# A change to a kernel

A Trainium2 kernel in raw Bass. Each change is traced through the code before it is run; then its result is given, and at the end why.

## The inputs

The reference program's inputs, by name, type and shape:

~~~text
L0_attn_hidden_states: float32 [1, 2048, 512]
L0_attn_q_w: float32 [512, 512]
L0_attn_q_b: float32 [512]
L0_attn_k_w: float32 [512, 512]
L0_attn_k_b: float32 [512]
L0_attn_v_w: float32 [512, 512]
L0_attn_v_b: float32 [512]
L0_attn_o_w: float32 [512, 512]
L0_attn_o_b: float32 [512]
L0_ffn_sw1: float32 [256, 512]
L0_ffn_swg: float32 [256, 512]
L0_ffn_sw2: float32 [512, 256]
L0_ffn_rw1: float32 [16, 256, 128]
L0_ffn_rwg: float32 [16, 256, 128]
L0_ffn_rw2: float32 [16, 128, 256]
L0_ffn_Wg: float32 [16, 512]
L0_ffn_Wdown: float32 [128, 512]
L0_ffn_Wup: float32 [512, 128]
L0_ffn_biases: float32 [16]
L1_attn_w_qkv: float32 [512, 1536]
L1_attn_w_out: float32 [512, 512]
L1_attn_q_gamma: float32 [32]
L1_attn_k_gamma: float32 [32]
L1_ffn_w_router: float32 [512]
L1_ffn_wq: float32 [512, 2048]
L1_ffn_bq: float32 [2048]
L1_ffn_wk: float32 [512, 1024]
L1_ffn_bk: float32 [1024]
L1_ffn_wv: float32 [512, 1024]
L1_ffn_bv: float32 [1024]
L1_ffn_wo: float32 [2048, 512]
L1_ffn_w_gate: float32 [512, 2048]
L1_ffn_w_up: float32 [512, 2048]
L1_ffn_w_down: float32 [2048, 512]
L1_ffn_ln1_w: float32 [512]
L1_ffn_ln2_w: float32 [512]
~~~

## The kernel

This version passes the check below. Parts that the changes do not touch are left out, as marked.

~~~python
from contextlib import ExitStack
import numpy as np
import concourse.bass as bass
from concourse import mybir
P = 128
F32 = mybir.dt.float32
F32R = mybir.dt.float32r
BF16 = mybir.dt.bfloat16
U32 = mybir.dt.uint32
I32 = mybir.dt.int32
ALU = mybir.AluOpType
ACT = mybir.ActivationFunctionType
AX = mybir.AxisListType.X
T = 2048
D = 512
NT = T // P
NC = D // P
TB = 512
NB = T // TB
BT = TB // P
BANK = 512
LN_EPS = 1e-5
RMS_EPS = 1e-6
NEG = -1e30
H0, HD = 16, 32
# ... lines 26 to 32 left out
def raw(ap):
    return ap.bitcast(F32)
class Chain:
    def __init__(self, eng, sem):
        self.eng, self.sem, self.n = eng, sem, 0
    def done(self, ins):
        self.n += 1
        ins.then_inc(self.sem, 1)
        self.eng.wait_ge(self.sem, self.n)
def mm3(pe, out, parts, start=True, stop=True, **kw):
    last = None
    for n, ((ah, al), (bh, bl)) in enumerate(parts):
        end = n == len(parts) - 1
        pe.matmul(out, ah, bh, start=start and n == 0, stop=False, **kw)
        pe.matmul(out, ah, bl, start=False, stop=False, **kw)
        last = pe.matmul(out, al, bh, start=False, stop=stop and end, **kw)
    return last
def mm32(pe, out, parts, start=True, stop=True, **kw):
    last = None
    for n, (a, b) in enumerate(parts):
        last = pe.matmul(out, a, b, start=start and n == 0, stop=stop and n == len(parts) - 1, **kw)
# ... lines 54 to 98 left out
class SplitWeights:
    def __init__(self, G, M, tag, jobs, cols=1024, ring=2, stage=None, first=0, held=0):
        self.ring, self.first, self.held = ring, first, held
        self.w_in = [G.sem(f"{tag}w_in{n}") for n in range(ring)]
        self.w_hi, self.w_lo = G.sem(tag + "w_hi"), G.sem(tag + "w_lo")
        self.pieces, self.upto = [], []
        for hi, lo, src in jobs:
            chunks, n = src.shape[1], src.shape[2]
            step = max(1, min(chunks, cols // n))
            for c in range(0, chunks, step):
                part = slice(c * n, (c + step) * n)
# ... lines 110 to 112 left out
    def at(self, n):
        return self.stage[:, (n + self.first) % self.ring, 0:self.pieces[n][0].shape[1]]
    def load(self, queue, first=0, end=None):
        for n in range(first, len(self.pieces) if end is None else end):
            src = self.pieces[n][2]
            if n >= self.ring:
                queue.wait_ge(self.w_lo, n - self.ring + 1)
            queue.dma_start(self.at(n).rearrange("p (c n) -> p c n", c=src.shape[1]), src
                            ).then_inc(self.w_in[n % self.ring], 16)
    def high(self, act, first=0, end=None):
        for n in range(first, len(self.pieces) if end is None else end):
            hi = self.pieces[n][0]
            if n >= self.held:
                act.wait_ge(self.w_in[n % self.ring], 16 * ((n - self.held) // self.ring + 1))
            act.activation(hi, self.at(n), ACT.Copy).then_inc(self.w_hi, 1)
    def low(self, dve, first=0, end=None):
        for n in range(first, len(self.pieces) if end is None else end):
            hi, lo = self.pieces[n][:2]
            dve.wait_ge(self.w_hi, n + 1)
            dve.tensor_tensor(lo, self.at(n), raw(hi), ALU.subtract).then_inc(self.w_lo, 1)
    def ready(self, pe, job):
        pe.wait_ge(self.w_lo, self.upto[job])
def stage_keys(nc, G, I, S, weights):
# ... lines 136 to 139 left out
    k_mm, v_mm, kx_ready, e_ready, r_ready = (G.sem("kv_" + n) for n in ("k_mm", "v_mm", "kx", "e", "r"))
# ... lines 141 to 144 left out
    G.wt_out = G.sem("kv_wtout")
# ... lines 146 to 151 left out
    with ExitStack() as stack:
# ... lines 153 to 172 left out
        def x(t, c):
            cols = slice(t * P, (t + 1) * P)
            return xTh[:, c, cols], xTl[:, c, cols]
# ... lines 176 to 201 left out
        def _(pe):
            def transposes(t):
                pe.wait_ge(xn_ready, t + 1)
                if t >= 2:
                    pe.wait_ge(lo_ready, t - 1)
                for c in range(NC):
                    last = pe.transpose(pss[XT[t % 2]][:, c * P:(c + 1) * P],
                                        xn[:, t % RING, c * P:(c + 1) * P], G.ident[:, :])
                last.then_inc(xt_ready, 1)
            def keys(t):
                if t >= 2:
                    pe.wait_ge(kx_ready, t - 1)
                pe.wait_ge(lo_ready, t + 1)
                mm3(pe, pss[K[t % 2]], [(x(t, c), w("k", c)) for c in range(NC)]).then_inc(k_mm, 1)
            def values(t):
                if t >= 1:
                    pe.wait_ge(v_ready, t)
                mm3(pe, pss[V], [(x(t, c), w("v", c)) for c in range(NC)]).then_inc(v_mm, 1)
# ... lines 220 to 268 left out
        def _(act):
            def root(g):
                act.wait_ge(var_ready, g + 1)
                act.activation(sd[:, g * BT:(g + 1) * BT], ve[:, g * BT:(g + 1) * BT], ACT.Sqrt).then_inc(sd_ready, 1)
# ... lines 273 to 279 left out
            def high(t):
                act.wait_ge(xt_ready, t + 1)
                act.activation(xTh[:, :, t * P:(t + 1) * P], turned(t), ACT.Copy).then_inc(hi_ready, 1)
# ... lines 283 to 328 left out
        def _(dve):
# ... lines 330 to 346 left out
            def low(t):
                dve.wait_ge(hi_ready, t + 1)
                cols = slice(t * P, (t + 1) * P)
                dve.tensor_tensor(xTl[:, :, cols], turned(t), raw(xTh[:, :, cols]), ALU.subtract).then_inc(lo_ready, 1)
# ... lines 351 to 415 left out
        G.sum_of = sum_of
def wait(eng, sem, value):
    if not isinstance(value, int) or value > 0:
        eng.wait_ge(sem, value)
# ... lines 420 to 424 left out
def stage_experts(nc, G, I, S):
    xl_mm, xl_hi, xl_lo = (G.sem("ex_" + n) for n in ("xl_mm", "xl_hi", "xl_lo"))
    w_in, wb_in = ([G.sem(f"ex_{n}{k}") for k in range(2)] for n in ("w_in", "wb_in"))
    w_hi, w_lo, g_mm, u_mm, rw_done = (G.sem("ex_" + n) for n in ("w_hi", "w_lo", "g_mm", "u_mm", "rw"))
    t_done, h_done, hh_done, hl_done, down_done = (G.sem("ex_" + n) for n in ("t", "h", "hh", "hl", "down"))
# ... lines 430 to 434 left out
    with ExitStack() as stack:
# ... lines 436 to 438 left out
        queries = SplitWeights(G, M, "atw_", [(G.wqh[:, :], G.wql[:, :], I["qT"].rearrange("(c p) n -> p c n", p=P))],
# ... lines 440 to 447 left out
        G.acc = acc
# ... lines 449 to 454 left out
        def _(sp):
            def load(e, par, early):
                if not early:
                    sp.wait_ge(w_lo, e - 1)
                sp.dma_start(ws[:, par, :], I["ew"][bass.ds(e, 1), :, :].rearrange("a p n -> (a p) n")
                             ).then_inc(w_in[par], 16)
                if not early:
                    sp.wait_ge(rw_done, (e - 1) * U)
                sp.dma_start(wb[:, par, :], S.wscr[bass.ds(e, 1), :].rearrange("a n -> (a n)").partition_broadcast(P)
                             ).then_inc(wb_in[par], 16)
# ... lines 465 to 518 left out
        def _(act):
# ... lines 520 to 532 left out
            def high(i, k):
                n = i * 2 * U + k
                act.wait_ge(h_done, n + 1)
                wait(act, down_done, n - RING + 1)
                act.activation(hh[:, k % RING, :], h[:, k % RING, :], ACT.Copy).then_inc(hh_done, 1)
# ... lines 538 to 554 left out
        def _(pool):
# ... lines 556 to 559 left out
            def low(i, k):
                n = i * 2 * U + k
                pool.wait_ge(hh_done, n + 1)
                wait(pool, down_done, n - RING + 1)
                pool.tensor_tensor(hl[:, k % RING, :], h[:, k % RING, :], raw(hh[:, k % RING, :]), ALU.subtract
                                   ).then_inc(hl_done, 1)
# ... lines 566 to 610 left out
def stage_attend0(nc, G, I):
# ... lines 612 to 614 left out
    G.u_mm = G.sem("o0_u_mm")
    acc_hi, acc_lo = G.sem("at_acc_hi"), G.sem("at_acc_lo")
    with ExitStack() as stack:
        M = Memory(nc, stack, "at_")
        qh, ql = G.wqh, G.wql
        weights = SplitWeights(G, M, "o0s_", [
            (h[:, :], l[:, :], I[n + "T"].rearrange("(c p) n -> p c n", p=P))
            for n, (h, l) in (("sw1", G.sw["sw1"]), ("swg", G.sw["swg"]), ("o", (qh, ql)))], cols=D)
# ... lines 623 to 639 left out
        def _(pe):
            def queries(b, groups):
                cols = slice(b * TB, (b + 1) * TB)
                for g in groups:
                    n = b * NC + g
                    wait(pe, e_done, n - 1)
                    wait(pe, r_done, n - 1)
                    mm3(pe, G.ps[4 + n % 2][:, :], [((qh[:, c * D + g * P:c * D + (g + 1) * P], ql[:, c * D + g * P:c * D + (g + 1) * P]),
                                                 (G.xTh[:, c, cols], G.xTl[:, c, cols])) for c in range(NC)]).then_inc(q_mm, 1)
# ... lines 649 to 774 left out
def stage_output0(nc, G, I, S):
    names = ("r", "t", "h", "hh", "hl", "ath", "atl", "o_mm", "x1")
    r_done, t_done, h_done, hh_done, hl_done, ath_done, atl_done, o_mm, x1_done = (G.sem("o0_" + n) for n in names)
# ... lines 778 to 787 left out
    with ExitStack() as stack:
# ... lines 789 to 795 left out
        weights = SplitWeights(G, M, "o0w_", jobs, cols=D, ring=NC, stage=G.stage)
# ... lines 797 to 884 left out
        def _(pe):
# ... lines 886 to 898 left out
            def output(t):
# ... lines 900 to 906 left out
                rows = slice(k * P, (k + 1) * P)
# ... lines 908 to 910 left out
                mm3(pe, G.ps[4 + t % 2][:, :], parts).then_inc(o_mm, 1)
            def transposes(t):
                pe.wait_ge(xn_ready, t + 1)
                if t < 2:
                    pe.wait_ge(h_done, 3)
                wait(pe, lo_ready, t - 1)
                for c in range(NC):
                    last = pe.transpose(G.ps[6 + t % 2][:, c * P:(c + 1) * P], xn[:, t % RING, c * P:(c + 1) * P],
                                        G.ident[:, :])
                last.then_inc(xt_ready, 1)
# ... lines 921 to 940 left out
            def queries(t):
                pe.wait_ge(lo_ready, t + 1)
                weights.ready(pe, 2)
                if t == 0:
                    pe.wait_ge(h_done, 2 * NB)
                else:
                    pe.wait_ge(row_sb, NB - 1)
                mm3(pe, G.ps[2 * t], [((G.xTh[:, c, t * P:(t + 1) * P], G.xTl[:, c, t * P:(t + 1) * P]),
                                       (G.qw[:, 0, c * D:(c + 1) * D], G.qw[:, 1, c * D:(c + 1) * D]))
                                      for c in range(NC)]).then_inc(q_mm, 1)
# ... lines 951 to 970 left out
        def _(act):
            def rectified(n):
                act.wait_ge(u_mm, 2 * n + 1)
                wait(act, hl_done, n - 1)
# ... lines 975 to 977 left out
            def highs(n):
# ... lines 979 to 981 left out
                act.activation(hsh[:, b % 2, half, :], r[n % 2], ACT.Copy).then_inc(hh_done, 1)
# ... lines 983 to 996 left out
            def high(t):
                act.wait_ge(xt_ready, t + 1)
                act.activation(G.xTh[:, :, t * P:(t + 1) * P], G.ps[6 + t % 2].rearrange("p (c n) -> p c n", c=NC),
                               ACT.Copy).then_inc(hi_ready, 1)
# ... lines 1001 to 1032 left out
        def _(dve):
            chain = Chain(dve, link)
            def gated(n):
                dve.wait_ge(t_done, n + 1)
                dve.wait_ge(u_mm, 2 * n + 2)
                dve.tensor_tensor(r[n % 2], G.ps[gate_bank(n) + 1][:, :], r[n % 2], ALU.mult).then_inc(h_done, 1)
            def lows(n):
                b, half = n // 2, n % 2
                dve.wait_ge(hh_done, n + 1)
                dve.tensor_tensor(hsl[:, b % 2, half, :], r[n % 2], raw(hsh[:, b % 2, half, :]), ALU.subtract
                                  ).then_inc(hl_done, 1)
            def attended(b, groups):
                for g in groups:
                    dve.wait_ge(ath_done, b * NC + g + 1)
                    hi, lo = split(b, g)
                    dve.tensor_tensor(lo, G.X[:, b * NC + g, :], raw(hi), ALU.subtract).then_inc(atl_done, 1)
            def total(t):
# ... lines 1050 to 1052 left out
                dve.tensor_tensor(G.X[:, t, :], G.ps[4 + t % 2][:, :], xr[:, t % 2, :], ALU.add).then_inc(x1_done, 1)
# ... lines 1054 to 1066 left out
            def low(t):
                dve.wait_ge(hi_ready, t + 1)
                cols = slice(t * P, (t + 1) * P)
                dve.tensor_tensor(G.xTl[:, :, cols], G.ps[6 + t % 2].rearrange("p (c n) -> p c n", c=NC),
                                  raw(G.xTh[:, :, cols]), ALU.subtract).then_inc(lo_ready, 1)
# ... lines 1072 to 1092 left out
            for t in range(NT):
# ... lines 1094 to 1104 left out
                for n in pieces_at(b, k):
                    weights.low(dve, n, n + 1)
                if b + 1 < NB and k in (1, 2):
                    attended(b + 1, (2 * k - 2, 2 * k - 1))
            low(NT - 1)
            score_columns(NB - 1)
            dve.wait_ge(pair_sb, NB)
def stage_qkv(nc, G, I, S):
    names = ("q_mm", "k_mm", "v_mm", "sq", "ms", "sd", "qn", "t1", "t2", "y", "yt_mm", "hh", "hl", "v_sb", "link", "tables", "ones")
# ... lines 1114 to 1120 stand in the diff
        w["q"] = G.qw[:, 0, :], G.qw[:, 1, :]
        weights = SplitWeights(G, M, "qkvw_", [
            (w[n][0][:, :], w[n][1][:, :], I["w_qkv"][:, k * D:(k + 1) * D].rearrange("(c p) n -> p c n", p=P))
            for k, n in ((1, "k"), (2, "v"))], cols=D, ring=NC, stage=G.stage, first=2 + 1 + NC, held=NC)
        tab = M.sb("tab", [P, 2, 2, NT, HD])
        sq = M.sb("sq", [P, 2, D])
        ms, sd, rs = (M.sb(n, [P, 2, H0]) for n in ("ms", "sd", "rs"))
# ... lines 1128 to 1135 stand in the diff
            def first_pair(b):
                for k in range(2):
                    sp.wait_ge(qk_out[k], 64 * (2 * b + 2))
                cols = slice(b * TB, (b + 1) * TB)
                for dst, which in ((G.q0, 0), (G.k0, 1)):
                    for n, part in enumerate((0, which, 1 - which)):
# ... lines 1142 to 1163 stand in the diff
            def x(t, c):
                cols = slice(t * P, (t + 1) * P)
                return G.xTh[:, c, cols], G.xTl[:, c, cols]
            def product(t, n, bank):
                return mm3(pe, G.ps[bank], [(x(t, c), (w[n][0][:, c * D:(c + 1) * D], w[n][1][:, c * D:(c + 1) * D]))
                                            for c in range(NC)])
            def transposes(t):
                for k in range(2):
                    pe.wait_ge(y_done, 2 * t + k + 1)
                    wait(pe, hl_done, 2 * (t - 1) + k + 1)
                    for g in range(NC):
                        last = pe.transpose(G.ps[6 + k][:, g * P:(g + 1) * P], t2[:, k, g * P:(g + 1) * P], G.ident[:, :])
                    last.then_inc(yt_mm, 1)
            def queries(t):
                if t >= 2:
                    pe.wait_ge(qn_done, 2 * (t - 2) + 1)
                    product(t, "q", 2 * (t % 2)).then_inc(q_mm, 1)
            def keys(t):
                if t >= 2:
                    pe.wait_ge(qn_done, 2 * (t - 2) + 2)
                if t == 0:
                    for c in range(NC):
                        pe.wait_ge(weights.w_lo, c + 1)
                        last = mm3(pe, G.ps[1], [(x(0, c), (w["k"][0][:, c * D:(c + 1) * D], w["k"][1][:, c * D:(c + 1) * D]))],
                                   start=c == 0, stop=c == NC - 1)
                    last.then_inc(k_mm, 1)
# ... lines 1190 to 1208 stand in the diff
        def _(act):
            def high(t):
                for k in range(2):
                    act.wait_ge(yt_mm, 2 * t + k + 1)
                    if t >= 2:
                        act.wait_ge(qk_out[t % 2], 64 * (t // 2))
                    act.activation(yh[:, t % 2, k, :, :], G.ps[6 + k].rearrange("p (g n) -> p g n", g=NC),
                                   ACT.Copy).then_inc(hh_done, 1)
            def squares(t, k):
                if k == 1:
                    act.wait_ge(k_mm, t + 1)
                elif t >= 2:
                    act.wait_ge(q_mm, t - 1)
                wait(act, ms_done, t)
                act.activation(sq[:, k, :], G.ps[2 * (t % 2) + k], ACT.Square).then_inc(sq_done, 1)
            def root(t):
                act.wait_ge(ms_done, t + 1)
                act.activation(sd[:, :, :], ms[:, :, :], ACT.Sqrt).then_inc(sd_done, 1)
            def value(t):
                act.wait_ge(v_mm, t + 1)
                if t >= 2:
# ... lines 1230 to 1265 stand in the diff
                    pool.wait_ge(qn_done, 2 * t + k + 1)
                    wait(pool, y_done, 2 * (t - 1) + k + 1)
                    pool.tensor_tensor(t1[:, k, :].rearrange("p (h d) -> p h d", h=H0),
                                       qn[:, k, :].rearrange("p (h d) -> p h d", h=H0),
                                       tab[:, k, 0, t, :].unsqueeze(1).to_broadcast([P, H0, HD]), ALU.mult).then_inc(t1_done, 1)
            pool.wait_ge(t1_done, 2 * NT)
            pool.memset(raw(G.k0[3 * HD:3 * HD + 2, :, :]), 1.0).then_inc(ones_done, 1)
            pool.wait_ge(ones_done, 2)
# ... lines 1274 to 1280 stand in the diff
                    dve.tensor_tensor(yl[:, t % 2, k, :, :], G.ps[6 + k].rearrange("p (g n) -> p g n", g=NC),
                                      raw(yh[:, t % 2, k, :, :]), ALU.subtract).then_inc(hl_done, 1)
            for t in range(NT):
# ... lines 1284 to 1292 stand in the diff
                chain.done(dve.reciprocal(rs[:, :, :], sd[:, :, :]))
                for k in range(2):
# ... lines 1295 to 1300 stand in the diff
                    q4 = qn[:, k, :].rearrange("p (h d) -> p h d", h=H0)
                    r4 = t2[:, k, :].rearrange("p (h d) -> p h d", h=H0)
                    half = HD // 2
                    for m in range(2):
                        sin = tab[:, k, 1, t, m * half:(m + 1) * half].unsqueeze(1).to_broadcast([P, H0, half])
                        last = dve.tensor_tensor(r4[:, :, m * half:(m + 1) * half],
                                                 q4[:, :, (1 - m) * half:(2 - m) * half], sin, ALU.mult)
                    last.then_inc(t2_done, 1)
                for k in range(2):
                    dve.wait_ge(t2_done, 2 * t + k + 1)
                    dve.wait_ge(t1_done, 2 * t + k + 1)
                    dve.tensor_tensor(t2[:, k, :], t2[:, k, :], t1[:, k, :], ALU.add).then_inc(y_done, 1)
            low(NT - 1)
class Plan:
    def __init__(self, b):
        back = WINDOW // P
        q0, q1 = b * BT, (b + 1) * BT
        keys = [(kt, max(q0, kt), min(q1 - 1, kt + back)) for kt in range(max(0, q0 - back), q1)]
        self.keys = sorted(keys, key=lambda k: -(k[2] - k[1]))
# ... lines 1320 to 1331 left out
def stage_attend1(nc, G, I, S):
    K3 = 3 * HD
    KM = K3 + 2
# ... lines 1335 to 1341 left out
    s_mm, p_done, av_mm, a_mm, a_red, m_done, mr_mm, mr_sb, o_sb, kones, link = (G.sem("l1_" + n) for n in (
# ... lines 1343 to 1346 left out
    w_in, w_hi, w_lo, clear = (G.sem("l1_" + n) for n in ("w_in", "w_hi", "w_lo", "clear"))
    first_in, far_ones = G.sem("l1_first_in"), G.sem("l1_far_ones")
# ... lines 1349 to 1352 left out
    LEAD = 37
    PLACES, PICKS = 4, 8
    MB = 3
    with ExitStack() as stack:
# ... lines 1357 to 1362 left out
        mx, nm = M.sb("mx", [P, 2, BT, 3]), M.sb("nm", [P, 2, BT])
        mrow = M.sb("mrow", [P, BT, 2 * HD], F32R)
# ... lines 1365 to 1369 left out
        order, before = M.sb("order", [P, SEL]), M.sb("before", [P, P])
# ... lines 1371 to 1373 left out
        edges, cutoff, carry = M.sb("edges", [P, BANK + P]), G.stage, M.sb("carry", [P, 4, 1])
# ... lines 1375 to 1381 left out
        def _(sp):
            def load(pair, par, early):
                if not early:
                    sp.wait_ge(av_mm, (pair - 1) * KEYS)
                rows = bass.ds(pair * 2 * HD, 2 * HD)
                for dst, which, sem in ((q, 0, q_in[par]), (k, 1, k_in[par])):
                    for n, part in enumerate((0, which, 1 - which)):
                        sp.dma_start(raw(dst[par][n * HD:(n + 1) * HD, :, :]),
                                     S.qk[which, part, rows, :].rearrange("(h d) t -> d h t", h=2)).then_inc(sem, 16)
                load_values(pair, par)
            def load_values(pair, par):
                sp.dma_start(v[par][:, :, :, :].rearrange("p t h n -> p (t h n)"),
                             S.v[bass.ds(pair, 1), :, :, :].rearrange("a p t n -> (a p) (t n)")).then_inc(v_in[par], 16)
            def store(unit_no, pair, b):
                sp.wait_ge(o_sb, unit_no + 1)
                for h in range(2):
                    rows = slice(h * 2 * HD, h * 2 * HD + HD)
                    sp.dma_start(S.o[bass.ds(pair * 2 * HD + h * HD, HD), b * TB:(b + 1) * TB], ob[rows, b % 2, :]
                                 ).then_inc(o_out[b % 2], 16)
# ... lines 1401 to 1406 stand in the diff
                for n, part in enumerate((0, which, 1 - which)):
                    sp.dma_start(raw(dst[0][n * HD:(n + 1) * HD, :, cols]),
                                 S.qk[which, part, 0:2 * HD, cols].rearrange("(h d) t -> d h t", h=2)
                                 ).then_inc(first_in, 16)
            load(1, 1, True)
            sp.dma_start(sr[:, :], S.score.partition_broadcast(P)).then_inc(sr_in, 16)
            load_routed_qkv(sp, G, I)
            def body(i, first, last):
                for u in range(2 * NB):
                    par, b, _, _, no = unit(i, u)
                    if last and u == NB + 1:
                        sp.wait_ge(o_out[0], 64 * (PAIRS * NB // 2 - 1))
                        sp.wait_ge(av_mm, (PAIRS - 1) * KEYS)
                        sp.dma_start(G.out_o[:, :, :], S.o[:, 0:TB].rearrange("(g p) t -> p g t", p=P)).then_inc(out_o_in, 16)
                    if last and u == NB + 2:
                        sp.wait_ge(o_out[1], 64 * (PAIRS * NB // 2 - 1))
                        sp.dma_start(dn[:, :], sums_of(S.den, 0, 2)).then_inc(den_in, 16)
                    if last and u == NB + 3:
                        sp.wait_ge(rden, 1)
                        sp.dma_start(sums_of(S.rden, 0, 2), dn[:, :]).then_inc(rden_out, 16)
                        sp.wait_ge(rden_out, 16)
                        for n in range(2):
                            sp.dma_start(z[:, n, :], S.rden[n, :, :]).then_inc(z_in, 16)
# ... lines 1430 to 1488 left out
        def _(pe):
# ... lines 1490 to 1515 left out
            def scores(i, u, j):
                par, b, keys, _, no = unit(i, u)
# ... lines 1518 to 1520 left out
                if j == 0:
                    pe.wait_ge(mr_sb, 2 * no + 2)
                    if isinstance(i, int) and i == 0 and u == NB:
                        pe.wait_ge(far_ones, 1)
# ... lines 1525 to 1531 left out
            def places():
                pe.wait_ge(sel_done, 1)
                pe.wait_ge(a_red, PAIRS * CHUNKS)
# ... lines 1535 to 1547 left out
            def values(i, u, j):
                par, b, keys, _, no = unit(i, u)
# ... lines 1550 to 1569 left out
            def body(i, first, last):
                for u in range(2 * NB):
# ... lines 1572 to 1574 left out
                    for j in range(0, steps, 2):
# ... lines 1576 to 1588 left out
                        for at in events[ahead:]:
                            maximum(*at)
                        values(i, u, j)
                        values(i, u, j + 1)
# ... lines 1593 to 1600 stand in the diff
            pool.iota(ordi[:, :], [[1, SEL]], base=1, channel_multiplier=0).then_inc(iota_done, 1)
            pool.wait_ge(iota_done, 4)
            pool.affine_select(out=before[:, :], in_=before[:, :], compare_op=ALU.is_gt, fill=0.0, base=0,
                               pattern=[[-1, P]], channel_multiplier=1).then_inc(iota_done, 1)
            def masked(i, u, j):
                par, b, keys, _, no = unit(i, u)
                kt, qa, qz = plans[b].keys[j]
                at, sign = (0, 1) if cut(b, j) == "diag" else ((qz - qa) * P, -1)
                tile = pt[:, step_part(b, j), :, at:at + P]
                pool.wait_ge(p_done, keys + j + 1)
                wait(pool, cut_done, cuts_upto(i, u, j) - 1)
                pool.tensor_tensor(turn[:, :], before[:, 0:2], before[:, 0:2], ALU.mult)
# ... lines 1613 to 1618 stand in the diff
                        if cut(u % NB, j) is not None:
                            masked(i, u, j)
            looped(pool, PAIRS // 2, body)
        @block.scalar
        def _(act):
            act.wait_ge(kones, 1)
            def exponentials(i, u, j):
                par, b, keys, _, no = unit(i, u)
                kt, qa, qz = plans[b].keys[j]
                n = keys + j
# ... lines 1629 to 1634 left out
            def output(i, u):
                par, b, keys, _, no = unit(i, u)
                act.wait_ge(av_mm, keys + len(plans[b].keys))
# ... lines 1638 to 1642 left out
            def rows(i, n):
# ... lines 1644 to 1652 left out
            def body(i, first, last):
                for u in range(2 * NB):
                    for j in range(0, len(plans[u % NB].keys), 2):
# ... lines 1656 to 1661 left out
                        for at in due(i, position(u, j + 1), last):
                            rows(*at)
                        if last and u == NB + 1 and j < 4:
                            half = slice(j // 2 * 2 * D, (j // 2 + 1) * 2 * D)
# ... lines 1666 to 1668 left out
                                           ACT.Copy).then_inc(w_hi, 1)
                if last:
                    output(i, 2 * NB - 1)
            looped(act, PAIRS // 2, body)
# ... lines 1673 to 1683 stand in the diff
                    return
                u, _, h, m, c, k0, k1 = sequence[n]
                b, width = u % NB, (k1 - k0) * P
                qt = b * BT + m
# ... lines 1688 to 1690 left out
                if diag or edge:
                    dve.memset(carry[:, n % 4, :], 0.0)
                    masked = edges[:, BANK + P - width:BANK + P] if diag else edges[:, 0:width]
                    dve.tensor_tensor_reduce(cutoff[:, n % 4, 0:width], G.ps[5 + n % MB][:, 0:width], masked, 1.0, NEG,
                                             ALU.add, ALU.max, mx[:, h, m, c:c + 1]).then_inc(a_red, 1)
                else:
                    dve.reduce_max(mx[:, h, m, c:c + 1], G.ps[5 + n % MB][:, 0:width], axis=AX).then_inc(a_red, 1)
                if chunks_upto[n] == (u // NB) * CHUNKS + chunks_before[u % NB] + plans[u % NB].chunks:
                    negate(i, u)
            def negate(i, u):
                par, b, _, chunks, no = unit(i, u)
                pieces = max(len(c) for _, c in plans[b].maxima)
                dve.wait_ge(a_red, chunks + plans[b].chunks)
                dve.tensor_reduce(nm[:, :, :], mx[:, :, :, 0:pieces], AX, ALU.max, negate=True).then_inc(nm_done, 1)
                dve.wait_ge(nm_done, no + 1)
                wait(dve, mr_mm, no)
                rows = mrow[:, :, :].rearrange("p m (h n) -> p h m n", h=2)
                dve.tensor_copy(rows[:, :, :, 0:1], nm[:, :, :].unsqueeze(3)).then_inc(mh_done, 1)
# ... lines 1709 to 1733 left out
            def onehots():
                dve.wait_ge(pos_mm, 1)
                tokens.done(dve.scalar_tensor_tensor(place[:, :], G.ps[6][:, 0:NT], 1.0, sel[:, :], ALU.add, ALU.mult))
# ... lines 1737 to 1739 left out
            def chosen():
                dve.wait_ge(pick_mm, 1)
                tokens.done(dve.tensor_copy(picked[:, :, :], G.ps[7][:, 0:2 * NS].rearrange("p (m n) -> p m n", n=2)))
# ... lines 1743 to 1748 stand in the diff
                    for j in range(len(plans[u % NB].keys)):
                        for at in due(i, position(u, j), last) if j % 2 else ():
                            reduce(*at)
# ... lines 1752 to 1755 left out
                    if last and u == 2 * NB - 2:
                        for n in range(2):
                            half = slice(n * 2 * D, (n + 1) * 2 * D)
                            dve.wait_ge(w_hi, n + 1)
                            dve.tensor_tensor(G.out_wl[:, half], wraw[:, 2 * n:2 * n + 2, :].rearrange("p c n -> p (c n)"),
                                              raw(G.out_wh[:, half]), ALU.subtract).then_inc(w_lo, 1)
# ... lines 1762 to 1775 left out
class Routed:
    def __init__(self, G, M):
        self.xs, self.sc = M.sb("xs", [P, NS, D]), M.sb("sc", [P, NS])
        self.cs = [M.sb("routed_cos", [P, NS, HDF]), M.sb("routed_sin", [P, NS, HDF])]
        self.hn, self.hT = M.sb("hn", [P, NS, D]), M.sb("hT", [P, NC, SEL])
        self.ln = M.sb("ln", [P, 2, NC])
        self.rows = M.sb("rows", [P, 2, D])
        self.ms, self.sd, self.rs = (M.sb(n, [P, NS]) for n in ("ms", "sd", "rs"))
        self.bias = M.sb("bias", [P, (NHQ + 2 * NHK) * HDF])
        self.sq_done, self.ms_done, self.sd_done, self.hn_done, self.hT_mm, self.hT_done, self.ln_in = (
            G.sem("ro_" + n) for n in ("sq", "ms", "sd", "hn", "hT_mm", "hT", "ln_in"))
        self.b_in = [G.sem(f"ro_b_in{k}") for k in range(3)]
    def load_bias(self, queue, I, k):
        FQ, FK = NHQ * HDF, NHK * HDF
        a, name, n = ((FQ, "bk", FK), (0, "bq", FQ), (FQ + FK, "bv", FK))[k]
        queue.dma_start(self.bias[:, a:a + n], I[name].partition_broadcast(P)).then_inc(self.b_in[k], 16)
    def normalise(self, dve, chain, x, k):
        dve.tensor_tensor(self.hn[:, :, :], x, x, ALU.mult).then_inc(self.sq_done, 1)
        dve.wait_ge(self.sq_done, k + 1)
        chain.done(dve.reduce_sum(self.ms[:, :], self.hn[:, :, :], axis=AX))
        dve.tensor_scalar(self.ms[:, :], self.ms[:, :], 1.0 / D, RMS_EPS, ALU.mult, ALU.add).then_inc(self.ms_done, 1)
        dve.wait_ge(self.sd_done, k + 1)
        chain.done(dve.reciprocal(self.rs[:, :], self.sd[:, :]))
        for m in range(NS):
            dve.tensor_scalar(self.hn[:, m, :], x[:, m, :], self.rs[:, m:m + 1], None, ALU.mult).then_inc(self.hn_done, 1)
    def root(self, act, k):
        act.wait_ge(self.ms_done, k + 1)
        act.activation(self.sd[:, :], self.ms[:, :], ACT.Sqrt).then_inc(self.sd_done, 1)
# ... lines 1804 to 1809 left out
    def weigh(self, dve, G, k):
        dve.wait_ge(self.ln_in, 32)
        for m in range(NS):
            dve.wait_ge(self.hT_mm, k * NS + m + 1)
            dve.tensor_tensor(self.hT[:, :, m * P:(m + 1) * P], G.ps[6 + m].rearrange("p (c n) -> p c n", c=NC),
                              self.ln[:, k, :].unsqueeze(2).to_broadcast([P, NC, P]), ALU.mult).then_inc(self.hT_done, 1)
def stage_output1(nc, G, I, S, R, out):
    ohi, olo, on, o_mm, res, zs_mm, link = (G.sem("o1_" + n) for n in ("hi", "lo", "on", "mm", "res", "zs_mm", "link"))
# ... lines 1818 to 1822 left out
    with ExitStack() as stack:
# ... lines 1824 to 1832 left out
        def _(sp):
            def values(b):
                wait(sp, olo, (b - 1) * NC)
                cols = slice(b * TB, (b + 1) * TB)
                sp.dma_start(o[b % 2][:, :, :], S.o[:, cols].rearrange("(g p) t -> p g t", p=P)).then_inc(o_in[b - 1], 16)
            sp.dma_start(dn[:, :], sums_of(S.den, 2, NB)).then_inc(den_in, 16)
            values(1)
            sp.wait_ge(rden, 1)
            sp.dma_start(sums_of(S.rden, 2, NB), dn[:, :]).then_inc(rden_out, 16)
# ... lines 1842 to 1844 left out
            for b in range(2, NB):
                sp.dma_start(z[:, b % 2, :], S.rden[b, :, :]).then_inc(z_in, 16)
# ... lines 1847 to 1850 left out
        def _(pool):
            def residual(t):
                if t >= 2:
                    pool.wait_ge(stored[t % 2], 16 * (t // 2))
                pool.dma_start(r[:, t % 2, :], S.r[t * P:(t + 1) * P, :]).then_inc(r_in[t % 2], 16)
            residual(0)
            residual(1)
            for m in range(NS):
                where = bass.IndirectOffsetOnAxis(G.idx[:, m:m + 1], 0)
                pool.indirect_dma_start(R.xs[:, m, :], None, S.xn, where).then_inc(gath, 16)
                for n, name in enumerate(("cos128", "sin128")):
                    pool.indirect_dma_start(R.cs[n][:, m, :], None, I[name], where).then_inc(gath, 16)
                pool.indirect_dma_start(R.sc[:, m:m + 1], None, S.score.unsqueeze(1), where).then_inc(gath, 16)
# ... lines 1864 to 1884 left out
        def _(dve):
            chain = Chain(dve, link)
            def normal(b, g):
# ... lines 1888 to 1890 left out
                dve.tensor_tensor(o[b % 2][:, g, :], G.ps[2 + g], o[b % 2][:, g, :], ALU.mult).then_inc(on, 1)
            def low(b, g):
                dve.wait_ge(ohi, b * NC + g + 1)
                dve.tensor_tensor(ol[:, b % 2, g, :], o[b % 2][:, g, :], raw(oh[:, b % 2, g, :]), ALU.subtract).then_inc(olo, 1)
# ... lines 1895 to 1909 left out
            for b in range(NB):
# ... lines 1911 to 1914 left out
                for k in range(BT):
# ... lines 1916 to 1918 left out
                    dve.tensor_tensor(r[:, t % 2, :], G.ps[t % 2], r[:, t % 2, :], ALU.add).then_inc(res, 1)
# ... lines 1920 to 1924 left out
        def _(pe):
# ... lines 1926 to 1934 left out
            for t in range(NT):
                b, k = t // BT, t % BT
                wait(pe, res, t - 1)
                rows = slice(k * P, (k + 1) * P)
# ... lines 1939 to 1956 left out
def stage_routed(nc, G, I, R, out):
    names = ("qk_mm", "qb", "t1", "y", "yt_mm", "yt", "v_mm", "v", "link")
    qk_mm, qb_done, t1_done, y_done, yt_mm, yt_done, v_mm, v_done, link = (G.sem("ro_" + n) for n in names)
# ... lines 1960 to 1969 left out
    with ExitStack() as stack:
# ... lines 1971 to 1981 left out
        xs, cs, sc, hn, hT = R.xs, R.cs, R.sc, R.hn, R.hT
# ... lines 1983 to 2021 left out
        def _(pe):
            pe.wait_ge(hT_done, NS)
            def transposes(n):
                pe.wait_ge(y_done, n + 1)
                wait(pe, yt_done, n - 1)
                for j in range(HB):
                    last = pe.transpose(G.ps[2 + n % 2][:, j * P:(j + 1) * P], y[:, n % 2, j * P:(j + 1) * P], G.ident[:, :])
                last.then_inc(yt_mm, 1)
            def values(n):
                u, m = vunits[n]
                wait(pe, v_done, n - 1)
                mm32(pe, G.ps[4 + n % 2], [(hT[:, c, m * P:(m + 1) * P], wv[:, c, u * BANK:(u + 1) * BANK])
                                           for c in range(NC)]).then_inc(v_mm, 1)
# ... lines 2035 to 2141 left out
        def _(dve):
            chain = Chain(dve, link)
            dve.wait_ge(b_in[0], 16)
            for n, (w, off, u, m, dst) in enumerate(units):
# ... lines 2146 to 2150 left out
                dve.tensor_tensor(qb[:, n % 2, :], G.ps[n % 2], bias[:, a:a + BANK], ALU.add).then_inc(qb_done, 1)
# ... lines 2152 to 2162 left out
                dve.tensor_tensor(y[:, n % 2, :], y[:, n % 2, :], t1[:, n % 2, :], ALU.add).then_inc(y_done, 1)
            dve.wait_ge(b_in[2], 16)
            for n, (u, m) in enumerate(vunits):
                dve.wait_ge(v_mm, n + 1)
                dve.tensor_tensor(v[:, m, u * BANK:(u + 1) * BANK], G.ps[4 + n % 2],
                                  bias[:, FQ + FK + u * BANK:FQ + FK + (u + 1) * BANK], ALU.add).then_inc(v_done, 1)
            def maxima(h):
# ... lines 2170 to 2176 left out
                dve.tensor_scalar(nm[:, h % 3, :], nm[:, h % 3, :], scale, None, ALU.mult).then_inc(nm_done, NS)
# ... lines 2178 to 2190 left out
            for m in range(NS):
                dve.wait_ge(wo_mm, m + 1)
                dve.tensor_tensor(x1[:, m, :], G.ps[m], xs[:, m, :], ALU.add).then_inc(x1_done, 1)
# ... lines 2194 to 2196 left out
            for f in range(NF):
                dve.wait_ge(sig_done, f + 1)
                chain.done(dve.tensor_tensor(sig[:, f % 2, :], G.ps[2 + f % 2][:, 0:SEL], sig[:, f % 2, :], ALU.mult))
                dve.tensor_tensor(qT[:, f, :], G.ps[2 + f % 2][:, SEL:2 * SEL], sig[:, f % 2, :], ALU.mult).then_inc(m_done, 1)
# ... lines 2201 to 2203 left out
            for m in range(NS):
                dve.wait_ge(dn_mm, m + 1)
                chain.done(dve.tensor_tensor(hn[:, m, :], G.ps[4 + m], x1[:, m, :], ALU.add))
                dve.tensor_scalar(hn[:, m, :], hn[:, m, :], gate[:, m:m + 1], None, ALU.mult).then_inc(delta_done, 1)
# ... lines 2208 to 2214 left out
        self.qk = dram("layer1_qk", [2, 2, D, T])
# ... lines 2216 to 2220 left out
class Globals:
    def __init__(self, nc, stack):
        self.nc, self.stack = nc, stack
        M = Memory(nc, stack)
        self.banks = stack.enter_context(nc.psum_tensor("banks", [P, 8, BANK], F32))
        self.ps = [self.banks[:, i, :] for i in range(8)]
        self.ident, self.identb = M.sb("ident", [P, P]), M.sb("identb", [P, P], BF16)
        self.identr = M.sb("identr", [P, P], F32R)
        self.upper, self.lower = M.sb("upper", [P, P], BF16), M.sb("lower", [P, P], BF16)
# ... lines 2230 to 2233 left out
        self.idx = M.sb("idx", [P, NS], U32)
        self.headsel = M.sb("headsel", [P, NC, P], F32R)
        self.sems = []
# ... lines 2237 to 2242 stand in the diff
        self.sems = []
def program(nc, I, out):
    S = Scratch(nc)
    with ExitStack() as stack:
        G = Globals(nc, stack)
# ... lines 2248 to 2285 left out
        with ExitStack() as routed:
# ... lines 2287 to 2295 left out
            R = Routed(G, Memory(nc, routed))
# ... lines 2297 to 2299 left out
def halves(g):
    return np.stack([g, np.roll(g, g.shape[0] // 2)])
# ... lines 2302 to 2309 left out
LAYOUT = {
# ... lines 2311 to 2315 left out
    "q_b": lambda a: a["L0_attn_q_b"].reshape(NC, P).T,
# ... lines 2317 to 2322 left out
    "wupT": lambda a: a["L0_ffn_Wup"].T,
    "sw1T": lambda a: a["L0_ffn_sw1"].T,
    "swgT": lambda a: a["L0_ffn_swg"].T,
# ... lines 2326 to 2333 stand in the diff
    **{n: (lambda a, n=n: a["L1_ffn_" + n])
       for n in ("wq", "bq", "wk", "bk", "wv", "bv", "wo", "w_gate", "w_up", "w_down")},
    "ew": lambda a: np.concatenate([a["L0_ffn_rw1"].transpose(0, 2, 1), a["L0_ffn_rwg"].transpose(0, 2, 1),
# ... lines 2337 to 2339 left out
def kernel(**inputs):
    import concourse.bacc as bacc
    from concourse.bass_utils import run_bass_kernel_spmd
    arrays = {name: np.ascontiguousarray(view(inputs)) for name, view in LAYOUT.items()}
# ... lines 2344 to 2352 left out
~~~

## The check

Each version is built for the chip and then run in the instruction-level simulator with its race detector on. The run must end, and the outputs must be finite and agree with the reference within bounds. A version can fail by a data race, a semaphore race, a deadlock, NaN or inf, wrong values, a read of memory that it has not written, or a refusal by the build. The simulator fills memory that was never written with NaN and refuses most reads of bytes that still belong to an earlier tile. The race detector takes semaphore waits and drains, with what follows from them, as order. Queue order serves between TensorE's matmuls and transposes, except in the row-tile case below; on another engine it does not order a compute instruction's write after an earlier compute instruction's read, whatever the distance. It also counts as data races, when nothing orders them, two engines on one PSUM bank and 32-partition quadrant, reads included; two matmuls from different row tiles of one tiling mode into one bank and quadrant; and two Pool instructions in which different Q7 cores both read or both write the same 16 partitions, the cores being counted from each operand's start partition. A wait on an engine's compute instruction covers its earlier compute instructions. Most reads of SBUF or PSUM bytes last written under another tensor's name are refused, padding included.

## Change 1, to the kernel above

~~~diff
--- before.py
+++ after.py
@@ -1114,7 +1114,8 @@
     q_mm, k_mm, v_mm, sq_done, ms_done, sd_done, qn_done, t1_done, t2_done, y_done, yt_mm, hh_done, hl_done, v_sb, link, tables, ones_done = (
         G.sem("qkv_" + n) for n in names)
     tab_in, first_in = G.sem("qkv_tab_in"), G.sem("qkv_first_in")
-    qk_out, v_out = ([G.sem(f"qkv_{n}{k}") for k in range(2)] for n in ("qk_out", "v_out"))
+    qk_out, v_out = ([G.lasting_sem(f"qkv_{n}{k}") for k in range(2)] for n in ("qk_out", "v_out"))
+    G.qk_out, G.v_out = qk_out, v_out
     with ExitStack() as stack:
         M = Memory(nc, stack, "qkv_")
         w = {n: (M.sb(n + "h", [P, NC * D], F32R), M.sb(n + "l", [P, NC * D], F32R)) for n in "kv"}
@@ -1128,8 +1129,13 @@
         qn, t1, t2 = (M.sb(n, [P, 2, D]) for n in ("qn", "t1", "t2"))
         yh, yl = M.sb("yh", [P, 2, 2, NC, P], F32R), M.sb("yl", [P, 2, 2, NC, P], F32R)
         vs = M.sb("vs", [P, 2, H0, 2 * HD])
-        gam = t2[:, 0, 0:4 * HD].rearrange("p (k m d) -> p k m d", k=2, m=2)
+        gam = t2[:, 0, 0:4 * HD]
+        gam4 = gam.rearrange("p (k m d) -> p k m d", k=2, m=2)
         cs = [t1[:, m, :].rearrange("p (t d) -> p t d", d=HD) for m in range(2)]
+        def store_heads(queue, t, k):
+            for part, y in enumerate((yh, yl)):
+                queue.dma_start(S.qk[k, part, :, t * P:(t + 1) * P].rearrange("(g p) t -> p g t", p=P),
+                                raw(y[:, t % 2, k, :, :])).then_inc(qk_out[t % 2], 16)
         block = stack.enter_context(nc.Block())
         @block.sync
         def _(sp):
@@ -1142,22 +1148,28 @@
                         sp.dma_start(raw(dst[n * HD:(n + 1) * HD, :, cols]),
                                      S.qk[which, part, 0:2 * HD, cols].rearrange("(h d) t -> d h t", h=2)
                                      ).then_inc(first_in, 16)
-            weights.load(sp, NC, None)
-            for t in range(NT):
-                rows = slice(t * P, (t + 1) * P)
+            def store_values(t):
                 sp.wait_ge(v_sb, t + 1)
                 sp.dma_start(S.v[:, :, t, :].rearrange("r p n -> p r n"),
                              vs[:, t % 2, :, :].rearrange("p (r h) n -> p r (h n)", h=2)).then_inc(v_out[t % 2], 16)
-                sp.wait_ge(hl_done, 2 * (t + 1))
-                for k in range(2):
-                    for part, y in enumerate((yh, yl)):
-                        sp.dma_start(S.qk[k, part, :, rows].rearrange("(g p) t -> p g t", p=P),
-                                     raw(y[:, t % 2, k, :, :])).then_inc(qk_out[t % 2], 16)
+            for k, n in enumerate(("cos32", "sin32")):
+                sp.dma_start(cs[k], I[n].rearrange("(t p) d -> p t d", p=P)).then_inc(tab_in, 16)
+            sp.dma_start(gam, I["gammas"].partition_broadcast(P)).then_inc(tab_in, 16)
+            weights.load(sp, NC, None)
+            for t in range(NT):
+                if t == NT - 1:
+                    store_values(t - 1)
+                    store_values(t)
+                for k in range(2 if t < NT - 1 else 1):
+                    if k == 0:
+                        sp.wait_ge(hl_done, 2 * (t + 1) - (t == NT - 1))
+                    store_heads(sp, t, k)
+                if t in (0, 1):
+                    store_values(t)
+                if 3 <= t < NT - 1:
+                    store_values(t - 1)
                 if t % BT == 1 and t > BT:
                     first_pair(t // BT - 1)
-            for k in range(2):
-                sp.wait_ge(v_out[k], 16 * NT // 2)
-                sp.wait_ge(qk_out[k], 64 * NT // 2)
             sp.wait_ge(first_in, 96 * (NB - 1))
         @block.tensor
         def _(pe):
@@ -1190,19 +1202,30 @@
                 else:
                     product(t, "k", 2 * (t % 2) + 1).then_inc(k_mm, 1)
             def values(t):
+                wait(pe, v_sb, t - 1)
                 if t == 0:
-                    weights.ready(pe, 1)
-                wait(pe, v_sb, t - 1)
-                product(t, "v", 4 + t % 2).then_inc(v_mm, 1)
+                    for c in range(NC):
+                        pe.wait_ge(weights.w_lo, NC + c + 1)
+                        last = mm3(pe, G.ps[4], [(x(0, c), (w["v"][0][:, c * D:(c + 1) * D], w["v"][1][:, c * D:(c + 1) * D]))],
+                                   start=c == 0, stop=c == NC - 1)
+                    last.then_inc(v_mm, 1)
+                else:
+                    product(t, "v", 4 + t % 2).then_inc(v_mm, 1)
             keys(0)
             keys(1)
             values(0)
+            queries(2)
             transposes(0)
-            for t in range(2, NT):
+            keys(2)
+            values(1)
+            transposes(1)
+            for t in range(3, NT):
                 queries(t)
                 keys(t)
                 transposes(t - 1)
-                values(t - 1)
+                if t >= 4:
+                    values(t - 2)
+            values(NT - 2)
             values(NT - 1)
             transposes(NT - 1)
         @block.scalar
@@ -1230,36 +1253,46 @@
                     act.wait_ge(v_out[t % 2], 16 * (t // 2))
                 act.activation(vs[:, t % 2, :, 0:HD], G.ps[4 + t % 2].rearrange("p (h d) -> p h d", h=H0),
                                ACT.Copy).then_inc(v_sb, 1)
-            weights.high(act)
+            weights.high(act, 0, NC)
             squares(0, 0)
+            weights.high(act, NC, NC + 2)
             squares(0, 1)
+            weights.high(act, NC + 2, NC + 3)
             root(0)
+            weights.high(act, NC + 3, 2 * NC)
+            squares(1, 0)
+            squares(1, 1)
             act.wait_ge(ones_done, 1)
-            for t in range(1, NT):
+            value(0)
+            root(1)
+            high(0)
+            squares(2, 0)
+            squares(2, 1)
+            value(1)
+            root(2)
+            high(1)
+            for t in range(3, NT):
                 squares(t, 0)
                 squares(t, 1)
                 root(t)
-                if t == 1:
-                    value(0)
                 high(t - 1)
-                if t >= 2:
-                    value(t - 1)
+                if t >= 4:
+                    value(t - 2)
+            value(NT - 2)
             value(NT - 1)
             high(NT - 1)
+            act.wait_ge(hh_done, 2 * NT)
+            act.wait_ge(hl_done, 2 * NT)
+            store_heads(act, NT - 1, 1)
         @block.gpsimd
         def _(pool):
-            for k, n in enumerate(("cos32", "sin32")):
-                pool.dma_start(cs[k], I[n].rearrange("(t p) d -> p t d", p=P)).then_inc(tab_in, 16)
-            for k, n in enumerate(("q_gamma", "k_gamma")):
-                for m in range(2):
-                    pool.dma_start(gam[:, k, m, :], I[n][m, :].partition_broadcast(P)).then_inc(tab_in, 16)
-            pool.memset(vs[:, :, :, HD:2 * HD], 1.0).then_inc(ones_done, 1)
-            pool.wait_ge(tab_in, 96)
+            pool.wait_ge(tab_in, 48)
             for k in range(2):
                 for m in range(2):
                     last = pool.tensor_tensor(tab[:, k, m, :, :], cs[m],
-                                              gam[:, k, m, :].unsqueeze(1).to_broadcast([P, NT, HD]), ALU.mult)
+                                              gam4[:, k, m, :].unsqueeze(1).to_broadcast([P, NT, HD]), ALU.mult)
             last.then_inc(tables, 1)
+            pool.memset(vs[:, :, :, HD:2 * HD], 1.0).then_inc(ones_done, 1)
             pool.wait_ge(tables, 1)
             for t in range(NT):
                 for k in range(2):
@@ -1274,7 +1307,7 @@
         @block.vector
         def _(dve):
             chain = Chain(dve, link)
-            weights.low(dve)
+            weights.low(dve, 0, NC + 2)
             def low(t):
                 for k in range(2):
                     dve.wait_ge(hh_done, 2 * t + k + 1)
@@ -1284,9 +1317,9 @@
                 dve.wait_ge(sq_done, 2 * (t + 1))
                 chain.done(dve.reduce_sum(ms[:, :, :], sq[:, :, :].rearrange("p k (h d) -> p k h d", h=H0), axis=AX))
                 wait(dve, sd_done, t)
+                dve.tensor_scalar(ms[:, :, :], ms[:, :, :], 1.0 / HD, RMS_EPS, ALU.mult, ALU.add).then_inc(ms_done, 1)
                 if t == 0:
-                    dve.wait_ge(tables, 1)
-                dve.tensor_scalar(ms[:, :, :], ms[:, :, :], 1.0 / HD, RMS_EPS, ALU.mult, ALU.add).then_inc(ms_done, 1)
+                    weights.low(dve, NC + 2, NC + 3)
                 if t >= 1:
                     low(t - 1)
                 dve.wait_ge(sd_done, t + 1)
@@ -1295,6 +1328,9 @@
                     dve.tensor_tensor(qn[:, k, :].rearrange("p (h d) -> p h d", h=H0),
                                       G.ps[2 * (t % 2) + k].rearrange("p (h d) -> p h d", h=H0),
                                       rs[:, k, :].unsqueeze(2).to_broadcast([P, H0, HD]), ALU.mult).then_inc(qn_done, 1)
+                if t == 0:
+                    weights.low(dve, NC + 3, 2 * NC)
+                    dve.wait_ge(tables, 1)
                 for k in range(2):
                     dve.wait_ge(qn_done, 2 * t + k + 1)
                     wait(dve, yt_mm, 2 * (t - 1) + k + 1)
@@ -1401,6 +1437,9 @@
                     one = slice(h * 2 * HD + HD, h * 2 * HD + HD + 1)
                     sp.dma_start(S.den[b, bass.ds(pair * 2 + h, 1), :], ob[one, b % 2, :]
                                  ).then_inc(o_out[b % 2], 16)
+            for n in range(2):
+                sp.wait_ge(G.qk_out[n], 64 * NT // 2)
+                sp.wait_ge(G.v_out[n], 16 * NT // 2)
             load_values(0, 0)
             cols = slice((NB - 1) * TB, T)
             for dst, which in ((q, 0), (k, 1)):
@@ -1593,8 +1632,8 @@
             looped(pe, PAIRS // 2, body)
         @block.gpsimd
         def _(pool):
-            pool.memset(raw(k[1][K3:KM, :, :]), 1.0).then_inc(far_ones, 1)
-            pool.wait_ge(far_ones, 1)
+            for n in range(2):
+                pool.wait_ge(G.v_out[n], 16 * NT // 2)
             pool.memset(before[:, :], 1.0).then_inc(iota_done, 1)
             pool.iota(numi[:, :], [[1, NT]], base=0, channel_multiplier=0).then_inc(iota_done, 1)
             pool.iota(parti[:, :], [[0, NT]], base=0, channel_multiplier=1).then_inc(iota_done, 1)
@@ -1613,6 +1652,9 @@
                 pool.affine_select(out=tile, in_=tile, compare_op=ALU.is_ge, fill=0.0, base=0,
                                    pattern=[[0, 2], [sign, P]], channel_multiplier=-sign).then_inc(cut_done, 1)
             pool.wait_ge(iota_done, 5)
+            pool.wait_ge(a_red, LEAD - 2 * BT)
+            pool.memset(raw(k[1][K3:KM, :, :]), 1.0).then_inc(far_ones, 1)
+            pool.wait_ge(far_ones, 1)
             def body(i, first, last):
                 for u in range(2 * NB):
                     for j in range(len(plans[u % NB].keys)):
@@ -1673,11 +1715,12 @@
         @block.vector
         def _(dve):
             chain = Chain(dve, link)
-            chain.done(dve.memset(edges[:, :], 0.0))
-            chain.done(dve.tensor_copy(mrow[:, :, :].rearrange("p m n -> p (m n)"), edges[:, 0:BT * 2 * HD]))
+            for n in range(2):
+                dve.wait_ge(G.v_out[n], 16 * NT // 2)
+            dve.memset(edges[:, P:BANK], 0.0)
+            dve.memset(mx[:, :, :, :], NEG)
             dve.tensor_copy(edges[:, BANK:BANK + P], G.lower[:, :])
-            chain.done(dve.tensor_copy(edges[:, 0:P], G.upper[:, :]))
-            dve.memset(mx[:, :, :, :], NEG).then_inc(kones, 1)
+            dve.tensor_copy(edges[:, 0:P], G.upper[:, :]).then_inc(kones, 1)
             dve.wait_ge(kones, 1)
             def reduce(i, n):
                 if sequence[n][1] == "rows":
@@ -1743,6 +1786,8 @@
                 tokens.done(dve.scalar_tensor_tensor(G.idx[:, :], picked[:, :, 0], float(P), picked[:, :, 1],
                                                      ALU.mult, ALU.add))
             for at in due(0, -1, False):
+                if at[1] == MB:
+                    chain.done(dve.tensor_copy(mrow[:, :, :].rearrange("p m n -> p (m n)"), edges[:, P:P + BT * 2 * HD]))
                 reduce(*at)
             def body(i, first, last):
                 for u in range(2 * NB):
@@ -2237,6 +2282,8 @@
     def sem(self, name):
         self.sems.append(self.nc.alloc_semaphore(name=name))
         return self.sems[-1]
+    def lasting_sem(self, name):
+        return self.nc.alloc_semaphore(name=name)
     def give_back_semaphores(self):
         self.nc.clear_and_free_semaphores(self.sems)
         self.nc.all_engine_barrier()
@@ -2326,8 +2373,7 @@
     "sw2T": lambda a: a["L0_ffn_sw2"].T,
     "w_qkv": lambda a: a["L1_attn_w_qkv"],
     "w_out": lambda a: a["L1_attn_w_out"],
-    "q_gamma": lambda a: halves(a["L1_attn_q_gamma"]),
-    "k_gamma": lambda a: halves(a["L1_attn_k_gamma"]),
+    "gammas": lambda a: np.concatenate([halves(a["L1_attn_q_gamma"]), halves(a["L1_attn_k_gamma"])]).reshape(-1),
     "w_router": lambda a: a["L1_ffn_w_router"].reshape(NC, P).T,
     "ln1_w": lambda a: a["L1_ffn_ln1_w"].reshape(NC, P).T,
     "ln2_w": lambda a: a["L1_ffn_ln2_w"].reshape(NC, P).T,
~~~

### Trace

1. The diff, in order.
- qkv: `qk_out` and `v_out` become `lasting_sem` and are kept in G.
- `gam` becomes a flat slice of `t2`, with `gam4` as its view. `store_heads` is new.
- SP: loads the tables, moves `store_values`, and drops its final waits on `v_out` and `qk_out`.
- PE: `values(0)` runs per chunk into ps4. Values lag one more tile.
- ACT: the weight highs are interleaved and the calls reordered. ACT issues the last head stores.
- Pool: waits for 48, and its memset of `vs` comes after the tables.
- DVE: the weight lows are split, and the wait on `tables` comes later.
- attend1: SP waits for both old store semaphores, while Pool and DVE wait for `v_out`. The `k[1]` ones come later, and the setup of `edges`, `mx` and `mrow` changes.
- `gammas` replaces two inputs.

2. Tables. `halves` gives [2, 32] for each gamma; concatenation gives [4, 32], flat 128. `gam` is `t2[:, 0, 0:128]`, and `gam4` reads it as k, m, d, the old order. Three DMAs give 48, so `pool.wait_ge(tab_in, 48)` is the full count. Could DVE overwrite `t2` while Pool reads gamma? The first DVE write to `t2` comes after `dve.wait_ge(tables, 1)`, now placed after the `qn` products, which touch only `qn`. Pool's own write of `t1` over `cs` follows `pool.wait_ge(tables, 1)`. Both are ordered.

3. Ones in `vs`. Pool raises `ones_done` to 1 after the tables. ACT waits for 1 before `value(0)`, and SP stores after `v_sb`. The second increment comes only after all `t1_done`, so it cannot stand in for the first.

4. Weight pieces, eight in all. ACT highs 0..3, `squares(0,0)`, highs 4..5, `squares(0,1)`, high 6, `root(0)`, high 7. DVE lows 0..5 need `w_hi` 6, raised before `squares(0,1)`. Keys(0) needs `w_lo` 4, so `k_mm` arrives. DVE then sends `ms_done`, does low 6 (high 6 precedes `root(0)`), waits for `sd_done`, writes `qn`, and does low 7. High 7 follows `root(0)` with only its load outstanding. SP loads pieces 4..7 on `w_lo` 1..4. There is no cycle.

5. `values(0)`: chunk c waits for `NC + c + 1`, so 5..8. `cols=D` makes one piece per chunk and V pieces are 4..7. Start is set at c = 0 only, all in ps4; the group is correct.

6. First PE trips: `queries(2)` needs `qn_done` 1, and `transposes(0)` needs `y_done` 1, 2 from DVE t=0, which after low 7 needs only Pool. `keys(2)` needs `qn_done` 2. `values(1)` writes ps5 for the first time. `transposes(1)` needs `y_done` 3, so DVE t=1: `sq_done` 4 from ACT squares(1), `sd_done` 2 from `root(1)`, and `hh_done` from `high(0)`. ACT reaches these through `value(0)`, whose `v_mm` 1 precedes `queries(2)` on PE. Then `squares(2,*)` need `q_mm` 1 and `k_mm` 3, both before `values(1)`; `value(1)` needs `v_mm` 2; `root(2)` needs DVE t=2; `high(1)` needs `yt_mm` 3. Each is already reachable.

7. Middle trip, t = 6. PE: queries, keys, `transposes(5)`, `values(4)` after `v_sb` 3. ACT: squares, root, `high(5)`, `value(4)`. `value(4)` waits for `v_out[0] >= 32`: stores 0 and 2. SP makes store 2 in trip 3, after `hl_done` 8, and that low comes from ACT trip 4. `high(5)` waits for `qk_out[1] >= 128`, the heads of 1 and 3, issued by SP trip 3. No ring closes.

8. End. Value stores: 0, 1, then 2..13 in trips 3..14, then 14 and 15. That is sixteen, 128 per parity. `value(14)` waits for 112, with store 12 in trip 13; `value(15)` waits for store 13 in trip 14. SP trip 15 stores head k=0 after `hl_done` 31, which is exactly its low. ACT waits for `hh_done` 32 and `hl_done` 32, then stores k=1. Per parity `qk_out` reaches 8·64 = 512, the count `64 * NT // 2` asks for. Could a later increment meet `first_pair`'s wait early? For b=0 it waits for 128, and the stores of tile 4 exist only after `high(4)` has waited for 128. Closed.

9. Banks: `queries(2)` rewrites ps0 after `qn_done` 1, which follows the square of ps0. ps4 is rewritten after `v_sb`. ps6 and ps7 still wait for `hl_done`.

10. Stores in flight across the stage. The source bytes are `yh`, `yl` and `vs`, and the DRAM targets are `S.qk` and `S.v`. The printed reads of those in attend1 are on SP behind waits for 512 and 128 on each semaphore; the Trainium skill states that only the full count means the data has landed. The semaphores are outside `self.sems`, so the clear does not meet the increments. Each other engine must be checked for writes over the old bytes. DVE and Pool wait for `v_out`, not for `qk_out`, so safety over `yh` and `yl` depends on placement, or on a later wait on something SP issued after its waits for 512. The `k[1]` ones are 16 KiB wide. If `q[1]` and `k[1]` are placed first, they lie over the 32 KiB of K and V weights, last read by PE before the stage end. Lines 1357 to 1373 are partly left out, so the places of `mx`, `edges` and ACT's probability tiles cannot be fixed. This remains open, with no printed conflict.

11. `far_ones`: Pool waits for `a_red` 37 - 8 = 29. DVE's lead reductions show no wait on Pool, and PE wants `far_ones` only at u = NB. The lead holding at most eight row entries cannot be read off. Before that wait Pool still finishes its iotas, `iota_done` 4 then 5. The memset starts at partition 96 and SP's loads of `k[1]` write partitions 0..95, so they are disjoint.

12. `edges`: zeros at [128, 512), upper at [0, 128), lower at [512, 640). All 640 columns are written without overlap, and the `kones` wait covers the four DVE instructions. `mrow` copies columns [128, 384), all zeros. It runs at n = 3. Is that before the first `negate`? Block 0 has at least eight chunks (two heads, four tiles), so `negate` comes later. `chain.done` orders the copy before the write of column 0. The test `at[1] == MB` matches once in the lead.

13. Forecast. The counts, the wait chains and the coverage of `edges` all close. The riskiest access is an attend1 write over `yh` or `yl` while the final head stores read them. SP's waits for 512 close it for SP's writes; for DVE, Pool and ACT it rests on placement, or on order that follows from SP's waits, in lines not printed. With no fault shown, a pass is the forecast, and a data race is the alternative.

Verdict before the run: it passes the check (chance of passing: 72 in 100).

### Result

The version passed the check.

## Why change 1 passed

A near version failed with a data race:

~~~text
RaceCondition: Single-core race (core 0)
WRITE(l1_before) without proper synchronization with prior op READ(qkv_vs) that updates qkv_v_out1 to 128, but this WRITE only waited on qkv_v_out1 >= 112 since its last clear or decrement (16 increments before that are not counted). The prior op is SDMA packets on HWDGE queue of SP (qSPDynamicHW) engines 0,1,2,3,4,5,6,7,8,9,10,11,12,13,14,15 (#227 on engine 0).
[cut]
~~~

From that version to this one:

~~~diff
--- before.py
+++ after.py
@@ -1633,4 +1633,6 @@
         @block.gpsimd
         def _(pool):
+            for n in range(2):
+                pool.wait_ge(G.v_out[n], 16 * NT // 2)
             pool.memset(before[:, :], 1.0).then_inc(iota_done, 1)
             pool.iota(numi[:, :], [[1, NT]], base=0, channel_multiplier=0).then_inc(iota_done, 1)
@@ -1653,4 +1655,5 @@
             pool.wait_ge(a_red, LEAD - 2 * BT)
             pool.memset(raw(k[1][K3:KM, :, :]), 1.0).then_inc(far_ones, 1)
+            pool.wait_ge(far_ones, 1)
             def body(i, first, last):
                 for u in range(2 * NB):
~~~

The removed lines of the qkv stage, `sp.wait_ge(v_out[k], 16 * NT // 2)` and its `qk_out` twin, used to let the stores finish before the next stage reused the space. Now the last `vs` stores may still be reading when attend1 begins. The easiest break is Pool's first write there, `pool.memset(before[:, :], 1.0)`. It is kept right by `pool.wait_ge(G.v_out[n], 16 * NT // 2)`, which asks for 128 on each parity: eight stores of 16.

The near version lacks that wait. It also lacks a later `pool.wait_ge(far_ones, 1)`, which comes after the memset of `before` and so cannot bear on this race. Its message names WRITE(l1_before) against READ(qkv_vs), a store on SP's queue that brings `qkv_v_out1` to 128. The strongest wait ordered before the write was 112. That number is `act.wait_ge(v_out[t % 2], 16 * (t // 2))` at t = 15, which covers the stores of the seven odd tiles 1 to 13 but not tile 15.

The rule comes from the message and from the Trainium skill's DMA page: a DMA's semaphore shows that it is done only at the full completion count, and a reusing engine that is ordered after that count is safe. `lasting_sem` keeps both semaphores out of `self.sems`, so the count remains available to attend1. SP's wait for 128 orders SP's own later work; it does not hold Pool's first memset.

On a chip. No chip run of this version is shown, and a pass in the simulator leaves that open.

The trace in hindsight. The forecast was right. Step 8 (counts of 128 and 512) and step 10 (in-flight stores across the stage) decided it. The trace reached the right hazard but only noted that "DVE and Pool wait for `v_out`"; it never named `before` over `vs`, and step 13 ranked `yh` and `yl` as riskiest. The near run shows the `vs` overlap is real. Step 10 on placement, and step 11 on the row entries in the lead, rested on left-out lines, as did step 12's single match of `MB` in the lead. The pass settles those doubts for the checker: no conflict over `yh` or `yl`, no cycle through `far_ones`.

To carry over. When a stage's final waits on its store semaphores move into the next stage, check every engine whose first write there may reuse a store's source bytes: ordering each after that store's full count makes it safe, while the count that an earlier ring wait reached does not cover that store.
